# A change to a kernel

A Trainium2 kernel in raw Bass. Each change is traced through the code before it is run; then its result is given, and at the end why.

## The inputs

The reference program's inputs, by name, type and shape:

~~~text
x: float32 [1354, 128]
adj: float32 [1354, 1354]
L0_gnn_W: float32 [128, 128]
L0_gnn_B: float32 [128]
L0_ffn_Wg: float32 [128, 8]
L0_ffn_bg: float32 [8]
L0_ffn_bias: float32 [8]
L0_ffn_W1: float32 [8, 128, 256]
L0_ffn_b1: float32 [8, 256]
L0_ffn_W2: float32 [8, 256, 128]
L0_ffn_b2: float32 [8, 128]
L1_gnn_gat_W: float32 [3, 128, 128]
L1_gnn_gat_a: float32 [3, 256, 1]
L1_gnn_edge_Wih: float32 [384, 128]
L1_gnn_edge_Whh: float32 [384, 128]
L1_gnn_edge_bih: float32 [384]
L1_gnn_edge_bhh: float32 [384]
L1_gnn_node_Wih: float32 [384, 128]
L1_gnn_node_Whh: float32 [384, 128]
L1_gnn_node_bih: float32 [384]
L1_gnn_node_bhh: float32 [384]
L1_ffn_router_w: float32 [8, 128]
L1_ffn_w1: float32 [8, 341, 128]
L1_ffn_w2: float32 [8, 128, 341]
L1_ffn_w3: float32 [8, 341, 128]
~~~

## The kernel

This version passes the check below. Parts that the changes do not touch are left out, as marked.

~~~python
from contextlib import ExitStack
import concourse.bass as bass
from concourse import mybir
F32 = mybir.dt.float32
F32R = mybir.dt.float32r
BF16 = mybir.dt.bfloat16
I32 = mybir.dt.int32
ALU = mybir.AluOpType
ACT = mybir.ActivationFunctionType
AX = mybir.AxisListType
P = 128
N = 1354
T = -(-N // P)
NP = T * P
CW = 512
C = -(-N // CW)
E = 8
# ... lines 18 to 36 left out
PARTS = 3
BUCKET = 104.0
BUCKETS = 40
# ... lines 40 to 46 left out
def width(c):
    return min(CW, N - c * CW)
def cols(c):
    return slice(c * CW, c * CW + width(c))
# ... lines 51 to 69 left out
PE0 = {
    1: [("turn", 0)], 3: [("unit", 6)], 4: [("unit", 7)], 6: [("unit", 8)], 7: [("unit", 9)], 11: [("unit", 10), ("unit", 11)], 12: [("mean", 1, 1)],
    13: [("var", 1, 1)], 15: [("logits", 1)], 17: [("turn", 1)], 18: [("unit", 12)], 19: [("mean", 2, 0)], 20: [("var", 2, 0), ("unit", 13)],
    22: [("unit", 14)], 23: [("unit", 15)], 24: [("unit", 16), ("unit", 17)], 26: [("mean", 1, 2)], 28: [("var", 1, 2)], 30: [("logits", 2)],
    32: [("htok", 0)], 33: [("turn", 2), ("hw", 0)], 34: [("hw", 1)], 35: [("hw", 2)], 36: [("hw", 3)], 37: [("mean", 2, 1)], 38: [("var", 2, 1)],
    41: [("htok", 1)], 42: [("hw", 4)], 43: [("hw", 5)], 45: [("hw", 6)], 46: [("hw", 7)]}
ACT0 = {
    0: [("sq", 9), ("ln", 9), ("arg", 7), ("exp", 7), ("inv", 9)], 2: [("arg", 8), ("sq", 10), ("ln", 10), ("inv", 10)], 3: [("exp", 8)],
    4: [("arg", 9), ("exp", 9)], 5: [("sq", 11), ("ln", 11), ("inv", 11)], 6: [("sq", 12), ("arg", 10), ("ln", 12), ("exp", 10), ("inv", 12)],
    7: [("arg", 11)], 8: [("exp", 11), ("sq", 13), ("ln", 13), ("inv", 13)], 12: [("center", 1, 1)], 13: [("var", 1, 1)],
    15: [("rank", 1), ("sq", 14), ("ln", 14), ("inv", 14)], 16: [("sq", 15), ("ln", 15), ("inv", 15)], 17: [("arg", 12), ("exp", 12)],
    18: [("sq", 16), ("arg", 13), ("ln", 16), ("exp", 13), ("inv", 16)],
    19: [("center", 2, 0), ("sq", 17), ("arg", 14), ("ln", 17), ("exp", 14), ("inv", 17)], 20: [("arg", 15), ("exp", 15)],
    21: [("var", 2, 0), ("arg", 16), ("exp", 16)], 22: [("arg", 17), ("exp", 17)], 23: [("neg", 0)], 24: [("neg", 1)], 25: [("neg", 2)],
    26: [("neg", 3)], 27: [("center", 1, 2), ("neg", 4)], 28: [("var", 1, 2)], 29: [("neg", 5)], 30: [("neg", 6)], 31: [("rank", 2)],
    32: [("htok", 0), ("neg", 7)], 33: [("hw", 0)], 34: [("hw", 1), ("neg", 8)], 35: [("hw", 2), ("neg", 9)], 36: [("hw", 3)],
    37: [("center", 2, 1), ("neg", 10)], 38: [("var", 2, 1)], 39: [("htok", 1)], 41: [("hw", 4)], 43: [("hw", 5)], 45: [("hw", 6)], 46: [("hw", 7)]}
DVE0 = {
    0: [("sign", 8), ("cut", 7), ("mult", 8)], 1: [("step", 8), ("sign", 9)], 2: [("mult", 9)], 3: [("step", 9), ("cut", 8)],
    4: [("sign", 10), ("mult", 10), ("step", 10)], 5: [("cut", 9)], 6: [("sign", 11), ("mult", 11), ("step", 11)], 7: [("cut", 10)],
    8: [("sign", 12), ("mult", 12)], 9: [("cut", 11), ("step", 12)], 10: [("sign", 13), ("mult", 13)],
    11: [("x1", 1), ("center", 1, 1), ("step", 13)], 13: [("scale", 1, 1)], 15: [("rank", 1), ("sign", 14), ("turn", 1)],
    16: [("cut", 12), ("mult", 14)], 17: [("cut", 13), ("x2", 0)], 18: [("step", 14), ("sign", 15)],
    19: [("center", 2, 0), ("mult", 15), ("step", 15), ("sign", 16)], 20: [("mult", 16), ("cut", 14), ("step", 16)],
    21: [("cut", 15), ("sign", 17), ("mult", 17)], 22: [("scale", 2, 0), ("step", 17), ("cut", 16)], 23: [("diag", 0), ("cut", 17)],
    25: [("x1", 2), ("center", 1, 2), ("diag", 1)], 26: [("diag", 2)], 27: [("diag", 3), ("diag", 4), ("diag", 5)], 28: [("scale", 1, 2)],
    29: [("diag", 6), ("diag", 7)], 30: [("rank", 2), ("diag", 8), ("turn", 2)], 31: [("diag", 9), ("diag", 10)], 32: [("mask", 0)],
    33: [("x2", 1), ("mask", 1)], 34: [("mask", 2)], 35: [("mask", 3)], 36: [("mask", 4)], 37: [("center", 2, 1)], 38: [("scale", 2, 1)],
    39: [("mask", 5)], 40: [("split", 0), ("mask", 6), ("mask", 7)], 42: [("mask", 8)], 43: [("mask", 9)], 46: [("split", 1)], 47: [("mask", 10)]}
LN_ORDER = [(1, 0)]
LN_ORDER += [x[1:] for q in range(C * E * M0) for x in PE0.get(q, []) if x[0] == "mean"]
# ... lines 101 to 124 stand in the diff
ACT1 = {0: [("gates", 1, 2)], 1: [("new", 1, 2)], 14: [("center", 3, 2)], 17: [("table",), ("var", 3, 2)],
        30: [("table",), ("rank", C + 2)]}
DVE1 = {
    0: [("mid", 1, 2)], 1: [("blend", 1, 2)], 2: [("add", 1, 2)], 5: [("ranks", 4)], 7: [("weights", 4)], 9: [("turn", 4)], 13: [("center", 3, 2)],
    18: [("scale", 3, 2)], 29: [("scores", 5)], 31: [("shares", 5)], 32: [("ranks", 5)], 34: [("weights", 5)], 39: [("turn", 5)]}
GBUF = 5
SPLIT_AFTER = 4 * T + 5
THREE = 6
def build(nc, xT_d, adjT_d, W_d, B_d, Wg_d, bg_d, bias_d, W1_d, b1_d, W2_d, b2_d,
          gW_d, gWT_d, ga_d, eWih_d, eWhh_d, ebih_d, ebhh_d, nWih_d, nWhh_d, nbih_d, nbhh_d,
          rw_d, w1_d, w3_d, w2_d, out_d, rows_d):
    with ExitStack() as ctx:
        def sb(name, shape, dt=F32):
            return ctx.enter_context(nc.sbuf_tensor(name, shape, dt))
        def sem(name):
            return ctx.enter_context(nc.semaphore(name))
# ... lines 141 to 156 left out
        xT = sb("xT", [P, N])
        zT = sb("zT", [P, NP])
# ... lines 159 to 240 left out
        GRU_BUF = [[[ge[:, i, :] for i in range(4)]] * C,
                   [[ge[:, 0, :], ge[:, 1, :], ge[:, 2, :], ES[c]] for c in range(C)]]
        rank = regR[:, 0:2 * 4 * E * E].rearrange("p (i n) -> p i n", i=2)
# ... lines 244 to 252 left out
        spread = pr_ring[:, 0:4, :].rearrange("p a n -> p (a n)").bitcast(BF16)[0:PARTS * BUCKETS, 0:K * N].rearrange("p (k n) -> p k n", k=K)
        share_b = nsT[:, CW:CW + K * CW // 2].bitcast(BF16).rearrange("p (k n) -> p k n", k=K)
        share = [x[0:PARTS * BUCKETS, :, :] for x in (share_a, share_b, share_c)]
# ... lines 256 to 296 left out
        bk = [ctx.enter_context(nc.psum_tensor(f"bank{i}", [P, CW], F32)) for i in range(8)]
# ... lines 298 to 301 left out
        B_MSG = [bk[1], bk[3], bk[4]]
# ... lines 303 to 311 left out
        GRU_BANK = [[[bk[1], bk[2], bk[3], bk[1], bk[2]]] * C] * 2
# ... lines 313 to 322 left out
        def unit_adj(g):
            c, a, k = unit(g)
            return adjT[0:rows(a), a:a + k, cols(c)]
        def unit_y(g):
            c, a, k = unit(g)
            return y_units[0:rows(a), g % RINGY, 0:k, 0:width(c)]
        def unit_t(g):
            c, a, k = unit(g)
            return t_units[0:rows(a), g % RINGT, 0:k, 0:width(c)]
        names = """x_in adjT_in0 adjT_in1 adjT_in2 adjT_first0 adjT_first1 adjT_first2 wts0_in gate_in W1_in ffn0_in gat_in gru_in node_in
            w13_in0 w13_in1 rw_in out_done const_raw const_set zpad_set pad_zero sel16_set wc0_ps wc0_set center_ps square_set rows_ps rows_act rows_dve
            w2_in0 w2_in1
            ln_mean ln_xc ln_sq ln_var ln_log ln_y0 ln_y2 ln_step ln_z z_hi z_split
            bgs_set W1_hi W1_lo b2_split msg_ps msg_set
            rec_sq rec_log rec_set newton_s newton_t newton_y sens_arg sens_exp w_ready gnn_mm
            x1_ready x2_ready x3_ready x4_ready
            logits_ps logits_read route_d route_e route_step gates_set gt_ps gt_set
            gate_ps h_ps h_relu h_gated y_mm v_ps v_set htok_ps htok_set hw_ps hw_set u18_set
            dcol_set offdiag_set neg_acc neg_max neg_ps gen_max gen_ps flag_set mask_set e18_mm e18_set nmask_set nmask_used ne18_set
# ... lines 342 to 348 stand in the diff
            if value > 0:
                eng.wait_ge(s[name], value)
        block = ctx.enter_context(nc.Block())
        def w13_part(e):
            return slice(e * STAGE, (e + 1) * STAGE)
        def flat(w):
            return w[:, :, :].rearrange("p a h -> p (a h)")
        def stage_w2(i):
            a, b, r = W2_PARTS[i]
            return stage[0:r, i % 2, 0:(b - a) * P].rearrange("p (m d) -> p m d", d=P)
        @block.sync
        def _(sp):
            def adjT_load(c):
                full = (T - 1) * P
                sp.dma_start(adjT[:, 0:T - 1, cols(c)],
                             adjT_d[0:full, cols(c)].rearrange("(t p) n -> p t n", p=P)).then_inc(s[f"adjT_in{c}"], 16)
                sp.dma_start(adjT[0:N - full, T - 1, cols(c)], adjT_d[full:N, cols(c)]).then_inc(s[f"adjT_in{c}"], 16)
            def adjT_first():
                for i in range(3):
                    sp.dma_start(adjT[:, 2 * i:2 * i + 2, cols(0)],
                                 adjT_d[2 * i * P:2 * (i + 1) * P, cols(0)].rearrange("(t p) n -> p t n", p=P)
                                 ).then_inc(s[f"adjT_first{i}"], 16)
                full = (T - 1) * P
                sp.dma_start(adjT[:, 6:T - 1, cols(0)],
                             adjT_d[6 * P:full, cols(0)].rearrange("(t p) n -> p t n", p=P)).then_inc(s["adjT_in0"], 16)
                sp.dma_start(adjT[0:N - full, T - 1, cols(0)], adjT_d[full:N, cols(0)]).then_inc(s["adjT_in0"], 16)
            sp.dma_start(xT[:, :], xT_d).then_inc(s["x_in"], 16)
# ... lines 376 to 400 left out
            for e in range(E):
# ... lines 402 to 404 left out
                if e == 1:
                    sp.wait_ge(s["x_edge"], C)
# ... lines 407 to 414 left out
            def gate_rows(c):
                w = width(c)
                sp.wait_ge(s["gt_set"], C + c + 1)
                sp.dma_start(rows_d[c * E:(c + 1) * E, 0:w], GT1[0:E, cols(c)]).then_inc(s["rows_out"], 16)
# ... lines 419 to 430 left out
            def store(c):
                sp.wait_ge(s["x4_ready"], c + 1)
                sp.dma_start(out_d[:, cols(c)], xT[:, cols(c)]).then_inc(s["out_done"], 16)
# ... lines 434 to 445 left out
        def _(pool):
# ... lines 447 to 454 left out
            pool.memset(zT[:, N:NP], 0.0).then_inc(s["zpad_set"], 1)
# ... lines 456 to 460 left out
            pool.tensor_scalar(cmat[:, :], ident[:, :], 1.0 / P, None, ALU.subtract).then_inc(s["zpad_set"], 1)
# ... lines 462 to 464 left out
            for ap, k, parts in ((sel16f, E, 2), (sel6, 6, PARTS)):
                for part in range(parts):
                    pool.affine_select(out=ap[:, :], in_=ap[:, :], compare_op=ALU.not_equal, fill=1.0, base=-k * part,
# ... lines 468 to 470 left out
            pool.tensor_copy(identb[:, :], ident[:, :]).then_inc(s["const_set"], 1)
            pool.tensor_scalar(bucket_col[:, 1:2], bucket_col[:, 0:1], BUCKETS + 0.5, float(BUCKETS), ALU.is_gt, ALU.mult).then_inc(s["bins_set"], 1)
            pool.tensor_scalar(bucket_col[:, 2:3], bucket_col[:, 0:1], 2 * BUCKETS + 0.5, float(BUCKETS), ALU.is_gt, ALU.mult).then_inc(s["bins_set"], 1)
            pool.wait_ge(s["bins_set"], 2)
            pool.tensor_tensor(bucket_col[:, 1:2], bucket_col[:, 1:2], bucket_col[:, 2:3], ALU.add).then_inc(s["bins_set"], 1)
            pool.wait_ge(s["bins_set"], 3)
            pool.tensor_tensor(bucket_col[:, 0:1], bucket_col[:, 1:2], bucket_col[:, 0:1], ALU.subtract).then_inc(s["bins_set"], 1)
            pool.tensor_copy(sel6b[:, :], sel6[:, :]).then_inc(s["const_set"], 1)
            pool.memset(b2x[:, :], 0.0).then_inc(s["pad_zero"], 1)
            pool.tensor_copy(GT0[:, :, :].rearrange("p i n -> p (i n)"), zero[:, 0:1].to_broadcast([P, 2 * CW])).then_inc(s["pad_zero"], 1)
            pool.wait_ge(s["w_ready"], UNITS)
            for t in range(T):
                r = rows(t)
                blk = adjT[0:r, t, t * P:t * P + r]
                pool.wait_ge(s["dcol_set"], t + 1)
# ... lines 486 to 491 stand in the diff
                pool.wait_ge(s[f"w13_in{e % 2}"], 16 * (e // 2 + 1))
                pool.tensor_copy(flat(w13hi)[:, w13_part(e)], stage[:, e % 2, :]).then_inc(s["w13_hi"], 1)
                pool.wait_ge(s["w13_hi"], e + 1)
                pool.tensor_tensor(flat(w13lo)[:, w13_part(e)], stage[:, e % 2, :], flat(w13hi)[:, w13_part(e)].bitcast(F32),
                                   ALU.subtract).then_inc(s["w13_lo"], 1)
            pool.wait_ge(s["r_set"], K * T)
            done = 0
            for i, (a, b, r) in enumerate(W2_PARTS):
                pool.wait_ge(s[f"w2_in{i % 2}"], 16 * (i // 2 + 1))
                for m in range(a, b):
                    pool.tensor_copy(w2_hi(m)[0:r, :], stage_w2(i)[:, m - a, :]).then_inc(s["w2_hi"], 1)
                pool.wait_ge(s["w2_hi"], b)
                for m in range(a, b):
                    ins = pool.tensor_tensor(w2_lo(m)[0:r, :], stage_w2(i)[:, m - a, :], w2_hi(m)[0:r, :].bitcast(F32), ALU.subtract)
                ins.then_inc(s["w2_split"], 1)
            pool.wait_ge(s["pv_mm"], C * K * T)
            for q in range(TILES1):
# ... lines 509 to 511 left out
                pool.tensor_tensor(mlo_buf(q)[0:r, 0:w], m1_buf(q)[0:r, 0:w], mhi_buf(q)[0:r, 0:w].bitcast(F32),
                                   ALU.subtract).then_inc(s["m_lo"], 1)
        CONSTS = 2 + 2 + PARTS + 2
        @block.scalar
        def _(act):
# ... lines 517 to 522 left out
            def ln_rsqrt(l, c):
# ... lines 524 to 528 left out
                nc.scalar.activation(y, v, ACT.Exp, scale=-0.5).then_inc(s["ln_y0"], 1)
# ... lines 530 to 544 left out
            def rec_first(g):
                act.wait_ge(s["rec_log"], g + 1)
                nc.scalar.activation(unit_y(g), unit_y(g), ACT.Exp, scale=-0.5).then_inc(s["rec_set"], 1)
# ... lines 548 to 550 left out
            def sensitivity(g):
                at(act, "sens_arg", g + 1)
                nc.scalar.activation(unit_y(g), unit_y(g), ACT.Exp, scale=-2.0).then_inc(s["sens_exp"], 1)
            def h_tokens(c):
                at(act, "htok_ps", c + 1)
                k = len(tiles(c))
                nc.scalar.copy(hTok[:, c * 4:c * 4 + k, :], B_SIDE[:, 0:k * P]).then_inc(s["htok_set"], 1)
            def head_products(t):
# ... lines 559 to 562 left out
                nc.scalar.copy(hW[:, t, :], B_SIDE[:, 0:K * P]).then_inc(s["hw_set"], 1)
                nc.scalar.copy(u[:, t, :], B_SIDE[:, K * P:K * P + 6]).then_inc(s["hw_set"], 1)
            def negative_part(t):
# ... lines 566 to 568 left out
                nc.scalar.activation(junk[0:r, t % 2, :], adjT[0:r, t, :], ACT.Relu, scale=-1.0,
# ... lines 570 to 574 left out
            def side(task):
# ... lines 576 to 586 left out
                elif kind == "center":
                    ln_square(*task[1:])
                elif kind == "var":
                    ln_rsqrt(*task[1:])
                elif kind == "rank":
                    router_exp(task[1])
                elif kind == "table":
# ... lines 594 to 600 left out
            def square_first(c):
                act.wait_ge(s["center_ps"], c + 1)
                nc.scalar.activation(squares[:, cols(c)], B_CENTER[c][:, 0:width(c)], ACT.Square).then_inc(s["square_set"], 1)
# ... lines 604 to 606 left out
            def rows_y0():
                act.wait_ge(s["rows_act"], 1)
                nc.scalar.activation(rstd[:, 1, :], rstd[:, 0, :], ACT.Exp, scale=-0.5).then_inc(s["rows_act"], 1)
# ... lines 610 to 624 left out
            nc.scalar.copy(Bb[:, :], B_SIDE[:, P:2 * P]).then_inc(s["wc0_set"], 1)
# ... lines 626 to 654 left out
            nc.scalar.copy(W1hi[:, 0:E // 2, :], W1f[:, 0:E // 2, :]).then_inc(s["W1_hi"], 1)
            nc.scalar.copy(W1hi[:, E // 2:E, :], W1f[:, E // 2:E, :]).then_inc(s["W1_hi"], 1)
# ... lines 657 to 679 left out
            side(("center", 2, C - 1))
            side(("var", 2, C - 1))
# ... lines 682 to 685 left out
            at(act, "nr_set", 1)
            nc.scalar.activation(regR[:, 712:745], bq[:, 2, :], ACT.Exp, scale=-1.0).then_inc(s["g_set"], 1)
            for c in range(C):
                at(act, "ns_mm", c + 1)
                nc.scalar.copy(nsT[:, cols(c)], B_NS[c][:, 0:width(c)]).then_inc(s["ns_set"], 1)
            def gates(n, c):
                g, w = n * C + c, width(c)
                (tr, tz, _, _), (b_r, b_z, _, _, _) = GRU_BUF[n][c], GRU_BANK[n][c]
                at(act, "gru_bias", 1)
                at(act, "gru_ps", g + 1)
                if n == 0:
                    at(act, "x_edge", c)
                nc.scalar.activation(tr[:, 0:w], b_r[:, 0:w], ACT.Tanh, scale=0.5, bias=gru_c[:, n, 0:1]).then_inc(s["gru_t"], 1)
                nc.scalar.activation(tz[:, 0:w], b_z[:, 0:w], ACT.Tanh, scale=0.5, bias=gru_c[:, n, 1:2]).then_inc(s["gru_t"], 1)
            def new(n, c):
                g, w = n * C + c, width(c)
# ... lines 702 to 707 stand in the diff
                elif task[0] == "new":
                    new(*task[1:])
                elif task[0] == "factor":
                    bucket_factor(task[1])
                elif task[0] == "spread":
                    spread_copy(task[1])
                elif task[0] == "turned":
                    share_copy(task[1])
                elif task[0] == "part":
                    share_part(*task[1:])
                elif task[0] == "support":
                    support(task[1])
                else:
                    side(task)
            def bucket_factor(c):
                a, b = c * 4, c * 4 + len(tiles(c))
                d = t_b[:, 0:(b - a) * K * BUCKETS]
                at(act, "d_set", c + 1)
                nc.scalar.activation(d, d, ACT.Exp, scale=BUCKET, bias=above[:, 0:1]).then_inc(s["x_exp"], 1)
            def spread_copy(i):
# ... lines 728 to 734 left out
                nc.scalar.activation(spread[:, k, cols(c)], bank, ACT.Relu, scale=-1.0, bias=one[0:PARTS * BUCKETS, 0:1]).then_inc(s["spread_set"], 1)
            def share_part(c, i):
# ... lines 737 to 739 left out
                nc.scalar.copy(share_parts(c)[:, :, :, i, :], d).then_inc(s["share_part"], 1)
            def share_copy(i):
# ... lines 742 to 744 left out
                nc.scalar.copy(share[c][:, k, :], src[0:PARTS * BUCKETS, 0:width(c)]).then_inc(s["share_set"], 1)
            def support(c):
                at(act, "pv_mm", K * T * (c + 1))
                at(act, "x3_ready", c - 1)
                if c == 0:
                    at(act, "x_edge", C)
                nc.scalar.copy(ES[c][:, 0:width(c)], B_ACC[:, 0:width(c)]).then_inc(s["es_set"], 1)
            def high(q):
# ... lines 753 to 755 left out
                nc.scalar.copy(mhi_buf(q)[0:r, 0:w], m1_buf(q)[0:r, 0:w]).then_inc(s["m_hi"], 1)
            def experts():
                act.preload_act_table_set("silu_and_others")
                at(act, "r_set", C * K * T)
                support(C - 1)
# ... lines 761 to 772 left out
            with act.If(general == 0):
                for i in range(C):
                    spread_copy(i)
                gates(0, 0)
# ... lines 777 to 779 left out
                new(0, 0)
# ... lines 781 to 784 left out
            with act.If(general == 1):
                for c in range(C):
                    gates(0, c)
                    new(0, c)
                for c in range(C):
# ... lines 790 to 793 left out
                    if c < 2:
                        support(c)
                        for task in [("table", "tanh"), ("gates", 1, c), ("new", 1, c)]:
                            gat_side(task)
                        for task in [("center", 3, c), ("table",), ("var", 3, c), ("rank", C + c)]:
# ... lines 799 to 801 left out
        def _(pe):
# ... lines 803 to 811 left out
            def ln_mean(l, c):
                n, w = LN_AT[l, c], width(c)
                at(pe, ["", "x1_ready", "x2_ready", "x3_ready"][l], c + 1)
                take_side("ln_xc", n + 1)
                nc.tensor.matmul(ln_bank(l, c)[:, 0:w], meanw[:, 0:1].to_broadcast([P, P]), xT[:, cols(c)],
# ... lines 817 to 837 left out
            def logits(n):
# ... lines 839 to 841 left out
                for i, t in enumerate(tiles(c)):
                    o = B_SIDE[:, i * E:(i + 1) * E]
                    mm = nc.tensor.matmul(o, zT[:, t * P:(t + 1) * P], (Wg, rw)[l][:, :], start=True, stop=True)
                mm.then_inc(s["logits_ps"], 1)
            def turn(n):
# ... lines 847 to 852 left out
            def h_tokens(c):
                at(pe, "ln_z", LN_AT[2, c] + 1)
                take_side("htok_set", c + 1)
                for i, t in enumerate(tiles(c)):
                    mm = nc.tensor.transpose(B_SIDE[:, i * P:(i + 1) * P], zT[:, t * P:(t + 1) * P], ident[:, :])
# ... lines 858 to 864 left out
            def head_products(t):
                take_side("hw_set", 2 * (t + 1))
                nc.tensor.matmul(B_SIDE[:, 0:K * P + 6], zT[:, t * P:(t + 1) * P], wcat[:, :],
                                 start=True, stop=True).then_inc(s["hw_ps"], 1)
            def side(task):
# ... lines 870 to 872 left out
                elif kind == "mean":
                    ln_mean(*task[1:])
                elif kind == "var":
                    ln_var(*task[1:])
                elif kind == "logits":
                    logits(task[1])
                elif kind == "turn":
                    turn(task[1])
# ... lines 881 to 889 left out
            for c in range(C):
                nc.tensor.matmul(B_CENTER[c][:, 0:width(c)], cmat[:, :], xT[:, cols(c)], start=True, stop=True).then_inc(s["center_ps"], 1)
# ... lines 892 to 894 left out
            def messages(c):
                for i, t in enumerate(tiles(c)):
                    mm = nc.tensor.matmul(B_MSG[c][0:rows(t), i * P:(i + 1) * P], xT[:, t * P:t * P + rows(t)], Wc[:, :], start=True, stop=True)
# ... lines 898 to 911 left out
            side(("mean", 1, 0))
            side(("var", 1, 0))
            side(("v",))
            pe.wait_ge(s["ffn0_in"], 80)
            side(("logits", 0))
# ... lines 917 to 956 left out
            def neighbours(j):
# ... lines 958 to 960 left out
                for c in range(C):
                    ns = nc.tensor.matmul(B_NS[c][:, 0:width(c)], hTok[0:r, j, :], adjT[0:r, j, cols(c)],
# ... lines 963 to 965 left out
            def scores(j):
# ... lines 967 to 971 left out
                for c in range(C):
                    mm = nc.tensor.matmul(B_E18[c][0:18, 0:width(c)], u18[0:r, j, 0, :], masks[0:r, j, cols(c)],
# ... lines 974 to 976 left out
            side(("mean", 2, C - 1))
            for j in range(8):
                scores(j)
            side(("var", 2, C - 1))
# ... lines 981 to 985 left out
            for j in range(8, T):
                scores(j)
# ... lines 988 to 995 left out
            with pe.If(any_negative == 1):
                for j in range(T):
                    r = rows(j)
                    at(pe, "nmask_set", j + 1)
                    for c in range(C):
                        mm = nc.tensor.matmul(B_E18[c][0:18, 0:width(c)], u18[0:r, j, 1, :], masks[0:r, j, cols(c)],
# ... lines 1002 to 1013 left out
            def new_product(n, c):
                w = width(c)
                nc.tensor.matmul(GRU_BANK[n][c][3][:, 0:w], gruw[:, 1, 2 * P:3 * P], zT[:, cols(c)], start=True, stop=True
                                 ).then_inc(s["gru_nh"], 1)
            def diagonal(n, c):
                for i, t in enumerate(tiles(c)):
                    r = rows(t)
                    mm = nc.tensor.matmul(GRU_BANK[n][c][4][:, i * P:i * P + r], dcol[0:r, t:t + 1].to_broadcast([r, P]),
                                          ident[0:r, 0:r], start=True, stop=True)
                mm.then_inc(s["diag_ps"], 1)
            def gates(n, c):
                w = width(c)
                src = ES[c][:, 0:w] if n else nsT[:, cols(c)]
                b_r, b_z, b_ni, _, _ = GRU_BANK[n][c]
                if n == 0:
# ... lines 1029 to 1031 left out
                    at(pe, "x_edge", c)
                else:
                    at(pe, "node_in", 32)
                    at(pe, "es_set", c + 1)
                    at(pe, "x_edge", C)
                    at(pe, "x3_ready", c)
                hz = zT[:, cols(c)]
# ... lines 1039 to 1041 left out
                nc.tensor.matmul(b_ni[:, 0:w], gruw[:, 0, 2 * P:3 * P], src, start=True, stop=True).then_inc(s["gru_ps"], 1)
            def mid(n, c):
                at(pe, "gru_t", 2 * (n * C + c + 1))
                new_product(n, c)
                diagonal(n, c)
            def gat_side(task):
                if task[0] == "gates":
                    gates(*task[1:])
                elif task[0] == "mid":
                    mid(*task[1:])
                elif task[0] == "spread":
                    spread_onehot(task[1])
                elif task[0] == "turned":
                    turn_share(task[1])
                else:
                    if task == ("logits", C):
# ... lines 1058 to 1094 left out
            def factor(p):
# ... lines 1096 to 1101 left out
                nc.tensor.matmul(B_F[p % F_RING][0:r, 0:w], spread[:, k, j * P:j * P + r], share[c][:, k, 0:w],
# ... lines 1103 to 1131 left out
            def down1(q):
# ... lines 1133 to 1135 left out
                if first:
                    at(pe, "x4_ready", c)
                    at(pe, "gru_a", 2 * C)
# ... lines 1139 to 1142 left out
            def experts():
                pe.wait_ge(s["w13_lo"], E)
                for q in range(TILES1):
# ... lines 1146 to 1151 left out
                    if q == THREE + 2:
                        at(pe, "gru_a", 2 * C)
                    at(pe, "s_gated", h_last(q) + 1)
                    x = (z3hi[:, cols(c)], z3lo[:, cols(c)])
# ... lines 1156 to 1166 left out
            with pe.If(general == 0):
                for i in range(C):
                    spread_onehot(i)
                gates(0, 0)
# ... lines 1171 to 1174 left out
                mid(0, 0)
# ... lines 1176 to 1179 left out
                for p in range(F_RING):
                    factor(p)
                for p in range(C * K * T):
                    attend(p, pr_ring[:, 4 + p % R_RING, :])
                    if p + F_RING < C * K * T:
                        factor(p + F_RING)
# ... lines 1186 to 1190 left out
            with pe.If(general == 1):
                for c in range(C):
                    gates(0, c)
                    mid(0, c)
                for c in range(C):
# ... lines 1196 to 1200 left out
                    if c < 2:
                        gates(1, c)
                        mid(1, c)
                        for task in [("mean", 3, c), ("var", 3, c), ("logits", C + c), ("turn", C + c)][:4 - c]:
# ... lines 1205 to 1208 left out
        def _(dve):
            def ln_center(l, c):
# ... lines 1211 to 1213 left out
                nc.vector.tensor_tensor(ln_buffers(l, c)[0], xT[:, cols(c)], ln_bank(l, c)[:, 0:w], ALU.subtract).then_inc(s["ln_xc"], 1)
            def ln_scale(l, c):
# ... lines 1216 to 1223 left out
                nc.vector.scalar_tensor_tensor(out=zT[:, cols(c)], in0=v, scalar=3.0, in1=xc, op0=ALU.subtract,
                                               op1=ALU.mult).then_inc(s["ln_z"], 1)
                if l in (1, 3):
                    hi, lo = (zhi[:, c % 2, 0:w], zlo[:, c % 2, 0:w]) if l == 1 else (z3hi[:, cols(c)], z3lo[:, cols(c)])
# ... lines 1228 to 1231 left out
                    nc.vector.tensor_copy(hi, zT[:, cols(c)]).then_inc(s["z_hi"], 1)
                    at(dve, "z_hi", k + 1)
                    nc.vector.tensor_tensor(lo, zT[:, cols(c)], hi.bitcast(F32), ALU.subtract).then_inc(s["z_split"], 1)
# ... lines 1235 to 1243 left out
            def newton_step(g):
                y = unit_y(g)
                at(dve, "newton_t", g + 1)
                nc.vector.scalar_tensor_tensor(out=y, in0=unit_t(g), scalar=2.0, in1=y, op0=ALU.subtract, op1=ALU.mult
# ... lines 1248 to 1257 left out
            def link(ins):
                step[0] += 1
                ins.then_inc(s["route_step"], 1)
                dve.wait_ge(s["route_step"], step[0])
            def x1(c):
                at(dve, "gnn_mm", UNITS_C * (c + 1))
                nc.vector.tensor_tensor(xT[:, cols(c)], xT[:, cols(c)], B_GNN[:, 0:width(c)], ALU.add).then_inc(s["x1_ready"], 1)
# ... lines 1265 to 1269 left out
            def route_scores(n):
# ... lines 1271 to 1281 left out
                nc.vector.tensor_tensor(D, L, m1.unsqueeze(2).to_broadcast([P, k, E]), ALU.subtract).then_inc(s["route_d"], 1)
# ... lines 1283 to 1289 left out
            def route_ranks(n):
                l, k, L, D, X, G, m1, m2 = route_views(n)
                g4 = [rank[:, i, 0:k * E * E].rearrange("p (t e f) -> p t e f", t=k, e=E) for i in range(2)]
# ... lines 1293 to 1299 left out
            def route_gates(n):
# ... lines 1301 to 1318 left out
                nc.vector.tensor_tensor(g16[:, 0:k, E:2 * E], G, g16[:, 0:k, 0:E].bitcast(F32), ALU.subtract).then_inc(s["gates_set"], 1)
# ... lines 1320 to 1324 left out
            def turned(n):
# ... lines 1326 to 1333 left out
                else:
                    nc.vector.tensor_copy(GT1[0:E, cols(c)], B_SIDE[0:E, 0:w]).then_inc(s["gt_set"], 1)
            usw = [u18[:, :, sg, :].rearrange("p t (r j) -> p t r j", r=PARTS) for sg in range(2)]
            def split_u(c):
                a, b = c * 4, c * 4 + len(tiles(c))
                at(dve, "hw_set", 2 * b)
                for part in range(PARTS):
                    src = (u if part == 0 else ur)[:, a:b, :]
                    link(nc.vector.tensor_copy(usw[0][:, a:b, part, :], src))
                    if part + 1 < PARTS:
                        link(nc.vector.tensor_tensor(ur[:, a:b, :], src, usw[0][:, a:b, part, :], ALU.subtract))
# ... lines 1345 to 1347 left out
            def row_diagonal(t):
                r = rows(t)
                at(dve, "dcol_set", t)
                nc.vector.tensor_tensor_reduce(rank[0:r, 0, 0:r], adjT[0:r, t, t * P:t * P + r], ident[0:r, 0:r], 1.0, 0.0,
# ... lines 1352 to 1358 left out
            def x2(c):
                at(dve, "y_mm", (c + 1) * E * M0)
                nc.vector.tensor_tensor(xT[:, cols(c)], xT[:, cols(c)], B_Y0[:, 0:width(c)], ALU.add).then_inc(s["x2_ready"], 1)
            def side(task):
# ... lines 1363 to 1375 left out
                elif kind == "center":
                    ln_center(*task[1:])
                elif kind == "scale":
                    ln_scale(*task[1:])
                elif kind == "rank":
                    route(task[1])
                elif kind == "turn":
                    turned(task[1])
# ... lines 1384 to 1393 left out
            def rows_step(i):
# ... lines 1395 to 1398 left out
                else:
                    dve.wait_ge(s["rows_dve"], 1)
                    nc.vector.scalar_tensor_tensor(out=rstd[:, 0, :], in0=rstd[:, 0, :], scalar=3.0, in1=rstd[:, 1, :], op0=ALU.subtract,
                                                   op1=ALU.mult).then_inc(s["rows_dve"], 1)
            def message(c):
                dve.wait_ge(s["msg_ps"], c + 1)
                dve.wait_ge(s["rows_dve"], 2)
                for i, t in enumerate(tiles(c)):
                    r = rows(t)
                    ins = nc.vector.scalar_tensor_tensor(out=msg[0:r, t, :], in0=B_MSG[c][0:r, i * P:(i + 1) * P], scalar=rstd[0:r, 0, t:t + 1],
                                                         in1=Bb[0:r, :], op0=ALU.mult, op1=ALU.add)
                ins.then_inc(s["msg_set"], 1)
# ... lines 1411 to 1444 left out
            nc.vector.tensor_tensor(b2lo[:, :], b2x[:, :], b2hi[:, :].bitcast(F32), ALU.subtract).then_inc(s["b2_split"], 1)
            def weights_low(i):
                half = slice(i * E // 2, (i + 1) * E // 2)
                dve.wait_ge(s["W1_hi"], i + 1)
                nc.vector.tensor_tensor(W1lo[:, half, :], W1f[:, half, :], W1hi[:, half, :].bitcast(F32), ALU.subtract).then_inc(s["W1_lo"], 1)
# ... lines 1450 to 1461 left out
            turned(0)
# ... lines 1463 to 1474 left out
            side(("center", 2, C - 1))
# ... lines 1476 to 1480 left out
            side(("scale", 2, C - 1))
            dve.wait_ge(s["gru_in"], 96)
            for n in range(2):
# ... lines 1484 to 1486 left out
                ins = nc.vector.tensor_copy(gru_c[:, n, 3:4], gru_b[:, n, 1, 2:3])
            ins.then_inc(s["gru_bias"], 1)
# ... lines 1489 to 1491 left out
            for c in range(C):
                at(dve, "e18_mm", 1)
                nc.vector.tensor_copy(e18[:, cols(c)], B_E18[c][0:18, 0:width(c)]).then_inc(s["e18_set"], 1)
            at(dve, "flag_set", 1)
            any_negative = dve.value_load(flag[0:1, 0:1], min_val=0, max_val=1)
            with dve.If(any_negative == 1):
# ... lines 1498 to 1500 left out
                for c in range(C):
                    at(dve, "nmask_used", 1)
                    at(dve, "e18_set", C)
                    nc.vector.tensor_tensor(e18[:, cols(c)], e18[:, cols(c)], B_E18[c][0:18, 0:width(c)], ALU.add).then_inc(s["ne18_set"], 1)
# ... lines 1505 to 1513 left out
            bin_raw, bin_no, rest, _, tmp = (bq[:, i, :].rearrange("p (t k) -> p t k", t=T) for i in range(5))
            e_plus = ecol[:, :, 0:K]
            link(nc.vector.tensor_scalar(bin_raw, e_plus, 1.0 / BUCKET, ROUND + BELOW / BUCKET, ALU.mult, ALU.add))
            link(nc.vector.tensor_scalar(bin_raw, bin_raw, ROUND, None, ALU.subtract))
            link(nc.vector.tensor_scalar(bin_no, bin_raw, 0.0, BUCKETS - 1.0, ALU.max, ALU.min))
            link(nc.vector.tensor_scalar(tmp, bin_no, BUCKET, BELOW, ALU.mult, ALU.subtract))
            link(nc.vector.tensor_tensor(rest, tmp, e_plus, ALU.subtract))
            nc.vector.tensor_scalar(rest, rest, -BUCKET / 2 - 1.0, BUCKET / 2 + 1.0, ALU.max, ALU.min).then_inc(s["nr_set"], 1)
            at(dve, "nr_set", 1)
            link(nc.vector.tensor_tensor(tmp, bin_raw, bin_no, ALU.subtract))
# ... lines 1524 to 1529 left out
            for i in range(PARTS):
                src = (g_col if i == 0 else tmp).rearrange("p t k -> p (t k)")
                link(nc.vector.tensor_copy(gpart[:, i, :], src))
                if i + 1 < PARTS:
                    link(nc.vector.tensor_tensor(bq[:, 4, :], src, gpart[:, i, :], ALU.subtract))
# ... lines 1535 to 1538 left out
            def mid(n, c):
                g, w = n * C + c, width(c)
                tr, tz, a, _ = (x[:, 0:w] for x in GRU_BUF[n][c])
                _, _, b_ni, b_nh, _ = GRU_BANK[n][c]
                at(dve, "gru_t", 2 * (g + 1))
                link(nc.vector.tensor_scalar(tr, tr, 0.5, 0.5, ALU.mult, ALU.add))
                at(dve, "gru_nh", g + 1)
                link(nc.vector.scalar_tensor_tensor(out=a, in0=b_nh[:, 0:w], scalar=gru_c[:, n, 3:4], in1=tr, op0=ALU.add, op1=ALU.mult))
                nc.vector.tensor_tensor(a, a, b_ni[:, 0:w], ALU.add).then_inc(s["gru_a"], 1)
            def blend(n, c):
                g, w = n * C + c, width(c)
                _, tz, a, d = (x[:, 0:w] for x in GRU_BUF[n][c])
                at(dve, "gru_n", g + 1)
                link(nc.vector.tensor_tensor(d, zT[:, cols(c)], a, ALU.subtract))
                link(nc.vector.scalar_tensor_tensor(out=d, in0=tz, scalar=1.0, in1=d, op0=ALU.add, op1=ALU.mult))
                link(nc.vector.scalar_tensor_tensor(out=d, in0=d, scalar=0.5, in1=a, op0=ALU.mult, op1=ALU.add))
            def add(n, c):
                g, w = n * C + c, width(c)
                d = GRU_BUF[n][c][3][:, 0:w]
                at(dve, "diag_ps", g + 1)
                link(nc.vector.tensor_tensor(d, d, GRU_BANK[n][c][4][:, 0:w], ALU.mult))
                nc.vector.tensor_tensor(xT[:, cols(c)], xT[:, cols(c)], d, ALU.add).then_inc(s["x3_ready" if n else "x_edge"], 1)
            def gat_side(task):
                if task[0] == "mid":
                    mid(*task[1:])
                elif task[0] == "blend":
                    blend(*task[1:])
                elif task[0] == "scores":
                    route_scores(task[1])
                elif task[0] == "shares":
                    route_shares(task[1])
                elif task[0] == "ranks":
                    route_ranks(task[1])
                elif task[0] == "weights":
# ... lines 1573 to 1575 left out
                elif task[0] == "top":
                    bucket_top(task[1])
                elif task[0] == "share":
# ... lines 1579 to 1582 left out
                elif task[0] == "rest":
# ... lines 1584 to 1586 left out
            def bucket_weights():
# ... lines 1588 to 1590 left out
                for i in range(PARTS):
                    g4 = gpart[:, i, :].rearrange("p (t k) -> p t k", t=T).unsqueeze(3).to_broadcast([P, T, K, BUCKETS])
                    ins = nc.vector.tensor_tensor(wc[:, :, i, :].rearrange("p t (k b) -> p t k b", k=K), onehot4, g4, ALU.mult)
                ins.then_inc(s["wc_set"], 1)
# ... lines 1595 to 1600 left out
            def group(c):
# ... lines 1602 to 1607 left out
                top = b_top[:, a:b, :].rearrange("p t k -> p (t k)")
                return a, b, n, shape, sums, x, d, top
            def bucket_top(c):
                a, b, n, shape, sums, x, d, top = group(c)
# ... lines 1612 to 1615 left out
                link(nc.vector.tensor_reduce(top, x, AX.X, ALU.max))
                nc.vector.tensor_tensor(d, x, top.unsqueeze(2).to_broadcast(shape), ALU.subtract).then_inc(s["d_set"], 1)
            def bucket_share(c):
                a, b, n, shape, sums, x, d, top = group(c)
# ... lines 1620 to 1627 left out
            def bucket_rest(c, i):
# ... lines 1629 to 1631 left out
                nc.vector.tensor_tensor(d, d, share_parts(c)[:, :, :, i, :], ALU.subtract).then_inc(s["share_rest"], 1)
            def numerator(p):
# ... lines 1634 to 1638 left out
                nc.vector.scalar_tensor_tensor(out=pr_ring[0:r, 4 + p % R_RING, 0:w], in0=adjT[0:r, j, cols(c)],
                                               scalar=g_col[0:r, j, k:k + 1], in1=B_F[p % F_RING][0:r, 0:w],
                                               op0=ALU.mult, op1=ALU.mult).then_inc(s["r_set"], 1)
            def experts():
                for q in range(TILES1):
# ... lines 1644 to 1658 left out
                    if c and m == LAG1 - 1:
                        at(dve, "y1_mm", c * M1)
                        nc.vector.tensor_tensor(xT[:, cols(c - 1)], xT[:, cols(c - 1)], B_Y1[:, 0:width(c - 1)], ALU.add).then_inc(s["x4_ready"], 1)
                at(dve, "y1_mm", TILES1)
                nc.vector.tensor_tensor(xT[:, cols(C - 1)], xT[:, cols(C - 1)], B_Y1[:, 0:width(C - 1)], ALU.add).then_inc(s["x4_ready"], 1)
            start = step[0]
            with dve.If(general == 0):
# ... lines 1666 to 1676 left out
                mid(0, 0)
# ... lines 1678 to 1687 left out
            slow = [0]
            def slow_link(ins):
                slow[0] += 1
                ins.then_inc(s["slow_step"], 1)
                dve.wait_ge(s["slow_step"], slow[0])
            def scored(h, j):
                c, k = divmod(h, K)
                r, w = rows(j), width(c)
                adj, v, x = adjT[0:r, j, cols(c)], pr_ring[0:r, 0, 0:w], pr_ring[0:r, 1, 0:w]
                slow_link(nc.vector.tensor_scalar(v, adj, 0.0, ecol[0:r, j, k:k + 1], ALU.is_gt, ALU.mult))
                slow_link(nc.vector.tensor_scalar(x, adj, 0.0, ecol[0:r, j, K + k:K + k + 1], ALU.is_lt, ALU.mult))
                slow_link(nc.vector.tensor_tensor(v, v, x, ALU.add))
                slow_link(nc.vector.tensor_scalar(x, adj, 0.0, NO_EDGE, ALU.is_equal, ALU.mult))
                slow_link(nc.vector.tensor_tensor(v, v, x, ALU.add))
                return r, w, adj, v
            with dve.If(general == 1):
# ... lines 1704 to 1711 stand in the diff
                    top, m, den = (pr_ring[:, i, 0:w] for i in (2, 3, 4))
                    peak = B_RDEN[:, 0:w]
                    slow_link(nc.vector.memset(top, NO_EDGE))
                    for j in range(T):
                        r, _, _, v = scored(h, j)
                        slow_link(nc.vector.tensor_tensor(top[0:r, :], top[0:r, :], v, ALU.max))
                    dve.sem_inc(s["slow_max"], 1)
                    at(dve, "slow_turn", h + 1)
                    for a in range(0, w, P):
                        n = min(P, w - a)
                        slow_link(nc.vector.tensor_reduce(gen[0:n, :], B_MROW[0:n, a:a + P], AX.X, ALU.max))
                        slow_link(nc.vector.tensor_scalar(pr_ring[0:n, 3, a:a + n], ident[0:n, 0:n], gen[0:n, 0:1], None, ALU.mult))
                    dve.sem_inc(s["slow_diag"], 1)
                    at(dve, "slow_m", h + 1)
                    slow_link(nc.vector.memset(den, 0.0))
                    for j in range(T):
                        n = 2 * h * T + j
                        r, _, adj, v = scored(h, j)
                        slow_link(nc.vector.tensor_tensor(v, v, peak[0:r, :], ALU.subtract))
                        dve.sem_inc(s["slow_v"], 1)
                        at(dve, "slow_p", n + 1)
                        slow_link(nc.vector.tensor_tensor(den[0:r, :], den[0:r, :], v, ALU.add))
                    dve.sem_inc(s["slow_den"], 1)
                    at(dve, "slow_d", h + 1)
                    slow_link(nc.vector.tensor_scalar(m, B_MROW[:, 0:w], float(K), None, ALU.mult))
                    slow_link(nc.vector.reciprocal(m, m))
                    for j in range(T):
                        n, p = (2 * h + 1) * T + j, h * T + j
                        at(dve, "r_set", p)
                        r, _, adj, v = scored(h, j)
                        slow_link(nc.vector.tensor_tensor(v, v, peak[0:r, :], ALU.subtract))
                        dve.sem_inc(s["slow_v"], 1)
                        at(dve, "slow_p", n + 1)
                        slow_link(nc.vector.tensor_tensor(v, v, m[0:r, :], ALU.mult))
                        at(dve, "pv_mm", p - 1)
# ... lines 1747 to 1754 stand in the diff
                            for task in [("ranks", C), ("weights", C), ("turn", C)]:
                                gat_side(task)
                for _ in range(between - step[0]):
                    link(nc.vector.memset(gen[:, :], 0.0))
                experts()
            step[0] = leave
def kernel(**inputs):
    import numpy as _np
    import concourse.bacc as _bacc
    from concourse import mybir as _mybir
    from concourse.bass_utils import run_bass_kernel_spmd as _run
    g = {k: _np.asarray(v) for k, v in inputs.items()}
    def cols3(b):
        return b.reshape(3, 128).transpose(1, 0)
    laid = {
        "xT": g["x"].transpose(1, 0),
# ... lines 1771 to 1807 left out
~~~

## The check

Each version is built for the chip and then run in the instruction-level simulator with its race detector on. The run must end, and the outputs must be finite and agree with the reference within bounds. A version can fail by a data race, a semaphore race, a deadlock, NaN or inf, wrong values, a read of memory that it has not written, or a refusal by the build. The simulator fills memory that was never written with NaN and refuses most reads of bytes that still belong to an earlier tile. The race detector takes semaphore waits and drains, with what follows from them, as order. Queue order serves between TensorE's matmuls and transposes, except in the row-tile case below; on another engine it does not order a compute instruction's write after an earlier compute instruction's read, whatever the distance. It also counts as data races, when nothing orders them, two engines on one PSUM bank and 32-partition quadrant, reads included; two matmuls from different row tiles of one tiling mode into one bank and quadrant; and two Pool instructions in which different Q7 cores both read or both write the same 16 partitions, the cores being counted from each operand's start partition. A wait on an engine's compute instruction covers its earlier compute instructions. Most reads of SBUF or PSUM bytes last written under another tensor's name are refused, padding included.

## Change 1, to the kernel above

~~~diff
--- before.py
+++ after.py
@@ -101,24 +101,23 @@
 LN_ORDER += [(2, C - 1)] + [(3, c) for c in range(C)]
 LN_AT = {key: n for n, key in enumerate(LN_ORDER)}
 MAIN_PE = {
-    (0, 0): [("spread", 3)], (0, 1): [("spread", 4)], (0, 2): [("spread", 5)], (0, 3): [("turned", 1)], (0, 4): [("spread", 6), ("gates", 0, 1)],
-    (0, 5): [("spread", 7)], (0, 6): [("spread", 8)], (0, 7): [("turned", 2)], (0, 9): [("mid", 0, 1)], (1, 7): [("gates", 0, 2)],
-    (1, 10): [("mid", 0, 2)], (2, 1): [("turned", 3)], (2, 9): [("turned", 4)], (2, 10): [("turned", 5), ("gates", 1, 0)], (3, 3): [("mid", 1, 0)],
-    (3, 10): [("turned", 6)], (4, 0): [("turned", 7)], (4, 4): [("turned", 8), ("mean", 3, 0)], (4, 7): [("var", 3, 0)], (4, 10): [("logits", 3)],
-    (6, 4): [("gates", 1, 1)], (6, 6): [("turn", 3), ("mid", 1, 1)], (7, 4): [("mean", 3, 1)], (7, 8): [("var", 3, 1)], (8, 5): [("logits", 4)]}
+    (0, 0): [("spread", 3)], (0, 1): [("spread", 4)], (0, 2): [("spread", 5)], (0, 3): [("turned", 1)], (0, 4): [("spread", 6)],
+    (0, 5): [("spread", 7)], (0, 6): [("spread", 8)], (0, 7): [("turned", 2)], (0, 8): [("gates", 0, 1)], (1, 2): [("mid", 0, 1)],
+    (2, 1): [("turned", 3)], (2, 3): [("gates", 0, 2)], (2, 6): [("mid", 0, 2)], (2, 9): [("turned", 4)], (2, 10): [("turned", 5)],
+    (3, 7): [("gates", 1, 0)], (3, 9): [("mid", 1, 0)], (3, 10): [("turned", 6)], (4, 0): [("turned", 7)], (4, 4): [("turned", 8)],
+    (5, 0): [("mean", 3, 0)], (5, 3): [("var", 3, 0)], (5, 8): [("logits", 3)], (6, 4): [("gates", 1, 1)], (6, 6): [("mid", 1, 1)],
+    (6, 8): [("turn", 3)], (7, 4): [("mean", 3, 1)], (7, 8): [("var", 3, 1)], (8, 5): [("logits", 4)]}
 MAIN_DVE = {
-    (0, 0): [("blend", 0, 0)], (0, 4): [("add", 0, 0)], (1, 0): [("mid", 0, 1)], (1, 4): [("blend", 0, 1)], (1, 6): [("add", 0, 1)],
-    (1, 7): [("top", 1)], (2, 0): [("share", 1)], (2, 1): [("rest", 1, 0)], (2, 2): [("rest", 1, 1)], (2, 4): [("mid", 0, 2)],
-    (2, 6): [("blend", 0, 2)], (2, 7): [("add", 0, 2)], (2, 10): [("top", 2)], (3, 3): [("share", 2)], (3, 4): [("rest", 2, 0)],
-    (3, 8): [("mid", 1, 0)], (3, 10): [("rest", 2, 1)], (4, 1): [("blend", 1, 0)], (4, 4): [("add", 1, 0)], (4, 8): [("center", 3, 0)],
-    (5, 0): [("scale", 3, 0)], (5, 7): [("scores", 3)], (6, 4): [("shares", 3), ("ranks", 3)], (6, 6): [("weights", 3)], (6, 7): [("turn", 3)],
-    (6, 9): [("mid", 1, 1)], (7, 2): [("blend", 1, 1)], (7, 4): [("add", 1, 1)], (7, 6): [("center", 3, 1)], (8, 5): [("scale", 3, 1)],
-    (8, 7): [("scores", 4)], (8, 10): [("shares", 4)]}
+    (1, 3): [("mid", 0, 1)], (1, 7): [("top", 1)], (2, 0): [("share", 1)], (2, 1): [("rest", 1, 0)], (2, 2): [("rest", 1, 1)],
+    (2, 7): [("mid", 0, 2)], (2, 10): [("top", 2)], (3, 3): [("share", 2)], (3, 4): [("rest", 2, 0)], (3, 10): [("rest", 2, 1)],
+    (4, 1): [("mid", 1, 0)], (5, 2): [("center", 3, 0)], (5, 6): [("scale", 3, 0)], (6, 0): [("scores", 3)], (6, 4): [("shares", 3), ("ranks", 3)],
+    (6, 7): [("weights", 3)], (6, 8): [("turn", 3)], (6, 9): [("mid", 1, 1)], (7, 2): [("blend", 1, 1)], (7, 4): [("add", 1, 1)],
+    (7, 6): [("center", 3, 1)], (8, 5): [("scale", 3, 1)], (8, 7): [("scores", 4)], (8, 10): [("shares", 4)]}
 MAIN_ACT = [
-    ("spread", 3), ("spread", 4), ("spread", 5), ("turned", 1), ("spread", 6), ("spread", 7), ("gates", 0, 1), ("spread", 8), ("new", 0, 1),
-    ("turned", 2), ("gates", 0, 2), ("factor", 1), ("part", 1, 0), ("part", 1, 1), ("part", 1, 2), ("turned", 3), ("new", 0, 2), ("turned", 4),
-    ("factor", 2), ("support", 0), ("gates", 1, 0), ("part", 2, 0), ("turned", 5), ("part", 2, 1), ("new", 1, 0), ("part", 2, 2), ("table",),
-    ("turned", 6), ("turned", 7), ("turned", 8), ("center", 3, 0), ("var", 3, 0), ("rank", 3), ("support", 1), ("table", "tanh"), ("gates", 1, 1),
+    ("spread", 3), ("spread", 4), ("spread", 5), ("turned", 1), ("spread", 6), ("spread", 7), ("spread", 8), ("turned", 2), ("gates", 0, 1),
+    ("new", 0, 1), ("factor", 1), ("part", 1, 0), ("part", 1, 1), ("part", 1, 2), ("turned", 3), ("gates", 0, 2), ("new", 0, 2), ("turned", 4),
+    ("turned", 5), ("factor", 2), ("part", 2, 0), ("part", 2, 1), ("support", 0), ("gates", 1, 0), ("part", 2, 2), ("turned", 6), ("turned", 7),
+    ("new", 1, 0), ("table",), ("turned", 8), ("center", 3, 0), ("var", 3, 0), ("rank", 3), ("support", 1), ("table", "tanh"), ("gates", 1, 1),
     ("new", 1, 1), ("center", 3, 1), ("table",), ("var", 3, 1), ("rank", 4)]
 PE1 = {
     0: [("gates", 1, 2)], 1: [("mid", 1, 2)], 9: [("turn", 4)], 12: [("mean", 3, 2)], 16: [("var", 3, 2)], 28: [("logits", 5)], 38: [("turn", 5)]}
@@ -342,7 +341,7 @@
             ns_mm ns_set col_ps col_set nr_set g_set bins_set bin_set wc_set s_ps s_red d_set x_exp b_free spread_ps spread_sq spread_set share_rest share_part share_ps share_set
             f_ps r_set pv_mm es_set
             slow_v slow_p slow_max slow_turn slow_diag slow_m slow_den slow_d slow_step
-            gru_ps gru_nh gru_t gru_a gru_n diag_ps x_edge gru_bias
+            gru_ps gru_nh gru_t gru_a gru_n gru_p gru_d diag_ps x_edge gru_bias
             w13_hi w13_lo w2_hi w2_split h1_ps h3_ps s_silu s_gated m_set m_hi m_lo y1_mm rows_out gate_in4""".split()
         s = {n: sem(n) for n in names}
         def at(eng, name, value):
@@ -486,6 +485,25 @@
                 pool.wait_ge(s["neg_acc"], t + 1)
                 pool.affine_select(out=blk, in_=blk, compare_op=ALU.not_equal, fill=0.0, base=0, pattern=[[-1, r]],
                                    channel_multiplier=1).then_inc(s["offdiag_set"], 1)
+            done = [0]
+            def link(ins):
+                done[0] += 1
+                ins.then_inc(s["gru_p"], 1)
+                pool.wait_ge(s["gru_p"], done[0])
+            def blend(n, c):
+                g, w = n * C + c, width(c)
+                tr, tz, a, d = (x[:, 0:w] for x in GRU_BUF[n][c])
+                pool.wait_ge(s["gru_n"], g + 1)
+                link(pool.tensor_tensor(d, zT[:, cols(c)], a, ALU.subtract))
+                link(pool.tensor_scalar(tz, tz, 0.5, 0.5, ALU.mult, ALU.add))
+                link(pool.tensor_tensor(d, d, tz, ALU.mult))
+                link(pool.tensor_tensor(d, d, a, ALU.add))
+                pool.wait_ge(s["gru_d"], g + 1)
+                link(pool.tensor_tensor(d, d, tr, ALU.mult))
+                pool.tensor_tensor(xT[:, cols(c)], xT[:, cols(c)], d, ALU.add).then_inc(s["x3_ready" if n else "x_edge"], 1)
+            for c in range(C):
+                blend(0, c)
+            blend(1, 0)
             pool.wait_ge(s["b_free"], 1)
             pool.wait_ge(s["r_set"], SPLIT_AFTER)
             for e in range(E):
@@ -702,6 +720,9 @@
                 a = GRU_BUF[n][c][2][:, 0:w]
                 at(act, "gru_a", g + 1)
                 nc.scalar.activation(a, a, ACT.Tanh, bias=gru_c[:, n, 2:3]).then_inc(s["gru_n"], 1)
+                if n == 0 or c == 0:
+                    at(act, "diag_ps", g + 1)
+                    nc.scalar.copy(GRU_BUF[n][c][0][:, 0:w], GRU_BANK[n][c][4][:, 0:w]).then_inc(s["gru_d"], 1)
             def gat_side(task):
                 if task[0] == "gates":
                     gates(*task[1:])
@@ -1704,8 +1725,6 @@
                 dve.sem_inc(s["b_free"], 1)
                 for c in range(C):
                     mid(0, c)
-                    blend(0, c)
-                    add(0, c)
                 for h in range(C * K):
                     c, k = divmod(h, K)
                     w = width(c)
@@ -1747,8 +1766,9 @@
                         nc.vector.tensor_tensor(pr_ring[0:r, 5 + p % 2, 0:w], v, adj, ALU.mult).then_inc(s["r_set"], 1)
                     if k == K - 1 and c < 2:
                         mid(1, c)
-                        blend(1, c)
-                        add(1, c)
+                        if c:
+                            blend(1, c)
+                            add(1, c)
                         for task in [("center", 3, c), ("scale", 3, c), ("scores", C + c), ("shares", C + c)]:
                             gat_side(task)
                         if c == 0:
~~~

### Trace

1. Hunks in order.
 - Hunk 1, schedules: `MAIN_PE`, `MAIN_DVE` and `MAIN_ACT` move the GRU tasks (0,1), (0,2), (1,0). DVE loses `blend` and `add` for (0,0), (0,1), (0,2), (1,0).
 - Hunk 2: adds semaphores `gru_p` and `gru_d`.
 - Hunk 3, Pool: new `blend` for these four groups on `ge`, `ES[0]`, `zT`, `xT`, placed before the `b_free` wait.
 - Hunk 4, ACT `new`: waits `diag_ps` and copies bank 4 of the group (`bk[2]`) to `tr`, incrementing `gru_d`.
 - Hunks 5 and 6: the general DVE branch drops the same calls and keeps `blend(1,1)`, `add(1,1)`.

2. Counts, with g = n*C + c and C = 3. The groups handled are g = 0, 1, 2, 3. `gru_d` is incremented once in each of these `new` calls, to 1, 2, 3, 4, and Pool waits for g+1 = 1..4. `gru_n` runs 1..4 the same way. `gru_p` takes five links per blend, 5 to 20, each waited on by Pool at its exact value. `new(1,1)` and `new(1,2)` skip the copy because `n == 0 or c == 0` is false, and DVE `add` still waits on `diag_ps` for them.

3. Arithmetic. The old form is ((tz+1)*(z-a))*0.5 + a. The new form is (z-a)*(0.5*tz+0.5) + a, then times `tr`, which holds the diagonal, then added to `xT`. These are equal up to rounding. All Pool operands are SBUF: `ge`, `ES`, `zT`, `xT`. The Trainium skill's PSUM page bars Pool from PSUM, and the ACT copy exists to bring the diagonal across. All operands start at partition 0, so each Q7 core stays on its own 16 partitions.

4. Is `tr` overwritten while DVE still needs it? DVE `mid` reads it in `link(... in1=tr ...)` and only then issues the add that increments `gru_a`. ACT waits `at(act, "gru_a", g + 1)` before the copy. That closes it.

5. Bank `bk[2]`. It is `b_z` and then the diagonal. PE `mid` waits `gru_t` 2*(g+1), so ACT has read `b_z` before `diagonal` writes. ACT waits `diag_ps` g+1 before reading. DVE meanwhile reads `b_nh` in `bk[1]` and `b_ni` in `bk[3]`, which are other banks. The next GRU write waits `x_edge` c, or `x_edge` C, or `x3_ready` c; each follows `gru_d`. The diagonal fills w columns: for c=2, 128+128+74 = 330.

6. Does Pool overwrite `d` while its last add still reads it? The final `tensor_tensor` on `xT` is not linked. Queue order gives no write-after-read order here. `blend(0,1)` first waits `gru_n` 2. That needs ACT `gates(0,1)`, which waited `x_edge` 1, the increment of that final add. The same holds for c=2. `blend(1,0)` writes `ES[0]`, and its `gru_n` 4 descends from PE `at(pe, "x_edge", C)`. Closed each time by the x_edge chain.

7. Reuse of `ge` by other engines. ACT `gates(0,c)` waits `x_edge` c before writing `tr`, `tz`. DVE `mid(0,1)` writes `a` after `gru_t` 4, behind the same wait. For n=1, ACT waits `gru_ps`, which follows PE `x_edge` C; for (1,1) it follows `x3_ready` 1, Pool's last add. `ES[0]` is read by PE as `src` before `gru_ps` 4, before Pool writes it. `support(2)` waits `x3_ready` 1.

8. Readers of `xT` and `zT`. PE `ln_mean(3,0)` waits `x3_ready` 1; DVE `center` and `scale` follow it, so `zT` is not rewritten under Pool. `x3_ready` is raised by Pool first and DVE afterwards. DVE `add(1,1)` depends on PE `gates(1,1)`, which waited for value 1, so the increments are ordered.

9. The `share_b` overlay. It is `nsT[:, 512:1280]`, 256 fp32 columns per k. Turned 3 writes 512..767, turned 4 768..1023, turned 5 1024..1279. `gates(0,1)` reads 512..1023 and `gates(0,2)` reads 1024..1353. ACT now does turned 3 before `gates 0 2`. Does that destroy its source? No: turned 3 touches only group 1's columns, already consumed. Turned 5 comes after ACT `gates(0,2)`, which waited `gru_ps` 3. The new order respects the overlay.

10. Deadlock, first trips. ACT `new` waits `diag_ps` g+1, but `gru_a` already needed `new_product` from the same PE `mid`, and `diagonal` directly follows it without a wait, so no new cycle. (0,1): PE gates at (0,8), ACT gates after turned 2, PE mid at (1,2), DVE mid at (1,3), ACT `new`, then factor 1 for DVE top at (1,7). Every arrow goes forward.

11. Middle and last trips. (0,2): PE (2,3) and (2,6), DVE (2,7), ACT `new` before turned 4, whose PE slot is (2,9). Then DVE top 2 at (2,10), factor 2, part 2 0, rest at (3,4), part 2 1, support 0. PE `gates(1,0)` at (3,7) needs `es_set` 1, which that support gives. PE mid (3,9) precedes turned 6 at (3,10), which keeps its old place beside rest (2,1). DVE mid(1,0) at (4,1) follows PE turned 7 at (4,0); ACT does turned 6 and 7 before `new(1,0)`, then turned 8 for PE (4,4). Means come at (5,0). No back edge is seen.

12. Does Pool hold up something its own blend needs? It splits `w13` only after `blend(1,0)`, which needs `node_in` 32 on PE. Sync waits `x_edge` C at e == 1, and only stages from e = 2 on can need a buffer freed by Pool. Where the node loads are issued is left out. The e == 1 wait fits loading them there, before any such stage, and x_edge C comes from the third Pool blend.

13. General branch. Both paths lose 16 DVE links (4 blends of 3, 4 adds of 1), so the padding `between - step[0]` keeps its difference. DVE can now reach `slow_max` before ACT's copy from `bk[2]` in `new(0,2)`. Whether PE's `B_MROW` or `B_RDEN` is that bank is left out, and whether the check's input takes this branch is not shown. This remains the open point.

14. Weighing. Printed lines give matched counts, legal operands and ordered reuse. The riskiest new access on the fast path is Pool's rewrite of `d` in the next blend, closed by `at(act, "x_edge", c)` ahead of `gru_n`. The residual risks are the left-out slow banks and the sync order. The forecast is a pass.

Verdict before the run: it passes the check (chance of passing: 77 in 100).

### Result

The version deadlocked.

~~~text
DeadlockException: Deadlock detected!
simulate(): machine quiescent with 11 timeline(s) still parked — deadlock:
  Core 0: ACT waits for DVE, DVE waits for PE, PE waits for ACT.
  The program has branches, so an instruction said to be still to come may never run.
  Core 0: ACT is stuck at I-1270 (TensorCopy, kernel.py:761): share_rest (Sem214) is 6 and must be >= 7. DVE I-7416 (TensorTensor, kernel.py:1648) would add 1, but comes 6 instructions after I-7405, where DVE is stuck; 2 more instructions would add to it.
  Core 0: DVE is stuck at I-7405 (EventSemaphore, just before kernel.py:1660): f_ps (Sem218) is 36 and must be >= 37. PE I-3792 (Matmult, kernel.py:1123) would add 1, but comes 3 instructions after I-3787, where PE is stuck; 62 more instructions would add to it.
  Core 0: PE is stuck at I-3787 (EventSemaphore, just before kernel.py:1132): es_set (Sem221) is 0 and must be >= 1. ACT I-1275 (TensorCopy, kernel.py:772) would add 1, but comes 3 instructions after I-1270, where ACT is stuck; 5 more instructions would add to it.
  Co
~~~

## Trying a fix

The printed text is cut after its third wait. ACT stops at `share_rest` 7 with 6 reached, likely in `("part", 2, 0)`. The missing increment is DVE's, likely from `("share", 2)` at (3, 3), which follows `numerator(36)`. DVE is held there at `f_ps` 37. PE issues `factor(36)` after `attend(33)`, the first product of column group 1, which likely waits `es_set` 1 so that `support(0)` can copy `B_ACC` first. `MAIN_ACT` now puts `("support", 0)` behind parts (2, 0) and (2, 1), closing the cycle. Support must precede part (2, 0). Moving `gates(1, 0)` up with it would fail: PE issues those gates at (3, 7), while DVE's rest at (3, 4) needs part (2, 0). Support 1 already stands before anything that needs column group 2 to run.

~~~diff
--- before.py
+++ after.py
@@ -117,5 +117,5 @@
     ("spread", 3), ("spread", 4), ("spread", 5), ("turned", 1), ("spread", 6), ("spread", 7), ("spread", 8), ("turned", 2), ("gates", 0, 1),
     ("new", 0, 1), ("factor", 1), ("part", 1, 0), ("part", 1, 1), ("part", 1, 2), ("turned", 3), ("gates", 0, 2), ("new", 0, 2), ("turned", 4),
-    ("turned", 5), ("factor", 2), ("part", 2, 0), ("part", 2, 1), ("support", 0), ("gates", 1, 0), ("part", 2, 2), ("turned", 6), ("turned", 7),
+    ("turned", 5), ("factor", 2), ("support", 0), ("part", 2, 0), ("part", 2, 1), ("gates", 1, 0), ("part", 2, 2), ("turned", 6), ("turned", 7),
     ("new", 1, 0), ("table",), ("turned", 8), ("center", 3, 0), ("var", 3, 0), ("rank", 3), ("support", 1), ("table", "tanh"), ("gates", 1, 1),
     ("new", 1, 1), ("center", 3, 1), ("table",), ("var", 3, 1), ("rank", 4)]
~~~

`support(0)` needs 33 attends and `x_edge` 3, both obtainable before DVE's share at (3, 3). It then releases PE's `attend(33)` and `factor(36)`. Parts (2, 0) and (2, 1) precede the gates at (3, 7), and part (2, 2) can still wait for the rest at (3, 10). No semaphore count changes. The remaining risk is a fault later in the run that the deadlock hid: a left-out sync or side-bank wait, or a race with Pool. A pass is more likely than not. Chance of passing: 77 in 100.

The patched version passed the check.

The run confirms that the reordered list lets every engine finish; it was not run on a chip. The patch cures the cycle and gives up no hunk. The message prints PE's wait for `es_set` 1 ahead of the increment that brings `f_ps` to 37. That this wait belongs to `attend(33)` is inferred, because the lines of `attend` and the value of `F_RING` are left out. "Support 1 already stands before anything that needs column group 2" is false: `("rank", 3)` precedes it, and its scores at (6, 0) follow `numerator(66)`. That is safe, since `factor(66)` follows `attend(63)`.

## Why change 1 failed

The rule is that in-order streams never advance once their current waits form a cycle, each needing an increment that stands behind another's wait. It comes from the message and the code. Before the change, the old `MAIN_ACT` protected these lines by copying `B_ACC` out before ACT waited for anything of DVE's share of group 2. A chip would hang too (not run): the Trainium skill's page on debugging hangs names unsatisfiable semaphore waits as a cause.

The trace in hindsight. Step 11 went wrong. It wrote "factor 2, part 2 0, rest at (3,4), part 2 1, support 0" and tied `es_set` only to "PE `gates(1,0)` at (3,7)". It skipped `("share", 2)`, and it assumed that PE could pass p = 33 without `support(0)`.

The printed code argued otherwise. `support` reads the single `B_ACC` at `pv_mm` = `K * T * (c + 1)`, so the next group's first product needs that copy done, and `factor(p + F_RING)` sits behind `attend`. The value of `F_RING` is left out, but the message lets it be inferred: `f_ps` stopped at 36, which is the `K * T` = 33 factors of group 0 and three more. The prefetch thus covers p = 33 to 35 and is too short for p = 36, where the share stands at (3, 3). The diff itself shows `("support", 0)` moving from before `("part", 2, 0)` to behind it.

The close "No back edge is seen" was false, and step 14's list of residual risks left this cycle out. Step 12 takes Pool's third blend as reached, which holds here. Step 13's open point is not this failure, and the patched version leaves those lines unchanged.

To carry over. When a static per-engine task list is reordered, compare the copy that frees a shared accumulator with every wait put ahead of it. Check whether those waits need work that the producer issues only after reusing that accumulator, counting the prefetch depth.
